# A change to a kernel

A Trainium2 kernel in raw Bass. Each change is traced through the code before it is run; then its result is given, and at the end why.

## The inputs

From the reference program:

~~~python
kernel_name = 'mk_seq_postln_d1_jaxref_r8_cdbf9e'
_drawn_inputs = setup_inputs
def setup_inputs(seed: int=0):
    np.random.seed(seed)
    _w = jnp.asarray
    def _L0_attn_setup():
        import jax, jax.numpy as jnp
        import numpy as np
        N_HEADS = 16
        HEAD_DIM = 64
        DIM = 128
        BATCH = 2
        SEQ = 256
        key = jax.random.key(seed)
        ks = jax.random.split(key, 6)
        hd = N_HEADS * HEAD_DIM
        scale_in = 1.0 / np.sqrt(DIM)
        scale_out = 1.0 / np.sqrt(hd)
        return {'x': jax.random.normal(ks[0], (BATCH, SEQ, DIM), dtype=jnp.float32), 'Wq': jax.random.normal(ks[1], (DIM, hd), dtype=jnp.float32) * scale_in, 'Wk': jax.random.normal(ks[2], (DIM, hd), dtype=jnp.float32) * scale_in, 'Wv': jax.random.normal(ks[3], (DIM, hd), dtype=jnp.float32) * scale_in, 'Wo': jax.random.normal(ks[4], (hd, DIM), dtype=jnp.float32) * scale_out, 'bo': jnp.zeros((DIM,), dtype=jnp.float32)}
    _L0_attn_in = _L0_attn_setup()
    def _L0_ffn_setup():
        import jax, jax.numpy as jnp
        import numpy as np
        TOP_K = 2
        key = jax.random.key(seed)
        k1, k2, k3, k4 = jax.random.split(key, 4)
        B, S, H, F, E = (2, 256, 128, 352, 8)
        hidden_states = jax.random.normal(k1, (B, S, H), dtype=jnp.float32)
        wqkv = jax.random.normal(k2, (3 * E, H), dtype=jnp.float32) * 0.02
        w1 = jax.random.normal(k3, (E, 2 * F, H), dtype=jnp.float32) * 0.02
        w2 = jax.random.normal(k4, (E, H, F), dtype=jnp.float32) * 0.02
        return {'hidden_states': hidden_states, 'wqkv': wqkv, 'w1': w1, 'w2': w2}
    _L0_ffn_in = _L0_ffn_setup()
    _d = {'L0_attn_x': _L0_attn_in['x'], 'L0_attn_Wq': _L0_attn_in['Wq'], 'L0_attn_Wk': _L0_attn_in['Wk'], 'L0_attn_Wv': _L0_attn_in['Wv'], 'L0_attn_Wo': _L0_attn_in['Wo'], 'L0_attn_bo': _L0_attn_in['bo'], 'L0_ffn_wqkv': _L0_ffn_in['wqkv'], 'L0_ffn_w1': _L0_ffn_in['w1'], 'L0_ffn_w2': _L0_ffn_in['w2']}
    _x0 = _d['L0_attn_x']
    _d['L0_attn_x'] = jax.random.normal(jax.random.fold_in(jax.random.key(seed), 1), (2, 1024, 128), dtype=_x0.dtype)
    del _x0
    return _d
def setup_inputs(seed=0):
    import zlib
    import numpy as np
    out = dict(_drawn_inputs(seed))
    spreads = {'L0_attn_bo': (0.0, 0.1)}
    factors = {'L0_ffn_wqkv': 8.0, 'L0_ffn_w1': 8.0, 'L0_ffn_w2': 8.0}
    for name, (base, spread) in spreads.items():
        noise = np.random.default_rng([zlib.crc32(name.encode()), seed]).standard_normal(out[name].shape)
        drawn = base * np.exp(spread * noise) if base else spread * noise
        out[name] = jnp.asarray(drawn.astype(out[name].dtype))
    for name, factor in factors.items():
        out[name] = (out[name] * factor).astype(out[name].dtype)
    return out
~~~

## The kernel

This version passes the check below. Parts that the changes do not touch are left out, as marked.

~~~python
from contextlib import ExitStack
import concourse.bass as bass
from concourse import mybir
ALU = mybir.AluOpType
ACT = mybir.ActivationFunctionType
AX = mybir.AxisListType
F32 = mybir.dt.float32
F32R = mybir.dt.float32r
F16 = mybir.dt.float16
I32 = mybir.dt.int32
P = 128
B, S, D = 2, 1024, 128
H, HD = 16, 64
E, F = 8, 352
T = B * S // P
TB = S // P
PAIRS = B * H // 2
VW = 2 * HD + 1
EPS = 1e-5
SCALE = HD ** -0.5
EXP_BIAS = 4.0
V_TOP = 32768.0
QK_TOP = 4096.0
XW_TOP = 16384.0
MAX_UNIT = 32768.0
QK_UNIT = QK_TOP / (D * XW_TOP * XW_TOP)
V_UNIT = V_TOP / (D * XW_TOP * XW_TOP)
CH = 8
PCH = 2 * CH
HALF = PAIRS // 2
LEAD_S = 3
LEAD_M = 14
PRO_MISC = 9
PRO_V = T
assert LEAD_M + 2 == PRO_V
JOBS = {0: ("values", 0), 1: ("maxima", 1), 2: ("project", 0), 4: ("project", 1), 6: ("project", 2), 8: ("project", 3),
        10: ("maxima", 0), 11: ("turn", 0), 12: ("add", 0), 13: ("turn", 1), 14: ("add", 1), 15: ("values", 1)}
FRONT_JOBS = {(9, 15): ("turnx", 0), (10, 9): ("turnx", 1), (10, 15): ("mix", 0), (11, 0): ("mix", 1), (13, 0): ("rank", 0)}
FRONT_WORK = (("vector", 9, 0, "statistics", 0), ("vector", 9, 0, "statistics", 1), ("vector", 9, 1, "statistics", 2),
              ("vector", 9, 2, "spread", 0), ("vector", 9, 2, "spread", 1),
              ("pool", 9, 5, "widen", 0), ("vector", 9, 6, "halve", 0),
              ("pool", 9, 9, "root", 0), ("pool", 9, 9, "root", 1), ("pool", 9, 10, "root", 2), ("pool", 9, 11, "root", 3),
              ("scalar", 9, 12, "apply", 0), ("scalar", 9, 14, "apply", 1), ("scalar", 10, 1, "apply", 2), ("scalar", 10, 4, "apply", 3),
              ("scalar", 10, 7, "rows", 0), ("scalar", 10, 10, "rows", 1), ("scalar", 10, 13, "rows", 2), ("scalar", 11, 1, "rows", 3),
              ("pool", 11, 5, "multiply", 0), ("vector", 11, 7, "top", 0), ("pool", 11, 11, "subtract", 0),
              ("vector", 11, 11, "sums", 0), ("vector", 11, 12, "invert", 0), ("pool", 11, 13, "values", 0),
              ("vector", 11, 15, "sums", 1), ("pool", 12, 3, "ratio", 0), ("vector", 12, 2, "best", 0),
              ("pool", 12, 6, "margin", 0), ("pool", 12, 6, "match", 0), ("vector", 12, 6, "first", 0),
              ("pool", 12, 10, "match", 1), ("vector", 12, 9, "second", 0), ("pool", 12, 13, "match", 2),
              ("vector", 12, 12, "first", 1), ("pool", 13, 0, "match", 3), ("pool", 13, 0, "count", 0),
              ("pool", 13, 1, "share", 0), ("vector", 13, 2, "total", 0), ("pool", 13, 5, "share", 1),
              ("vector", 13, 5, "weight", 0), ("pool", 13, 6, "over", 0), ("vector", 13, 6, "tally", 0),
              ("pool", 13, 9, "summed", 0), ("vector", 13, 8, "tally", 1), ("pool", 13, 12, "place", 0),
              ("vector", 13, 11, "where", 0), ("pool", 13, 15, "where", 1), ("pool", 15, 9, "passed", 0),
              ("vector", 15, 10, "owner", 0), ("pool", 15, 14, "owner", 1))
SEND_AT = {divmod(PCH * 14 + (8 * n) // 3, PCH): n for n in range(12)}
LATE_WORK = {0: (("values", 0),), 1: (("sums", 1), ("ratio", 0), ("best", 0), ("margin", 0)),
             2: (("match", 0), ("first", 0), ("match", 1)), 3: (("second", 0), ("match", 2), ("first", 1)),
             4: (("match", 3), ("count", 0)), 5: (("share", 0), ("total", 0)), 6: (("share", 1), ("weight", 0)),
             7: (("over", 0), ("tally", 0), ("summed", 0)), 8: (("tally", 1), ("place", 0)),
             9: (("where", 0), ("where", 1)), 10: (("passed", 0), ("owner", 0), ("owner", 1))}
LATE_RANK = 6
LATE_LOGITS = 3
LATE_SEND = 8
FRONT_SCALAR = {(11, 10): "products", (12, 5): "logits"}
PIECES = ((0, 3), (3, 6), (6, 8))
PAD = 4
NBB = T + E - 1
ROW = D + 2
NOWHERE = 1 << 20
F_CHUNKS = [(0, 128), (128, 128), (256, 96)]
def jobs_of(pp):
    def has(kind, k):
        if kind == "project":
            return pp + 2 < PAIRS
        if kind == "maxima":
            return k == 1 or pp + 1 < PAIRS
        if kind == "values":
            return pp < HALF
        return pp > 0
    own = {slot: job for slot, job in JOBS.items() if has(*job)}
    own.update({slot: job for (pair, slot), job in FRONT_JOBS.items() if pair == pp})
    left = [(slot, *own[slot]) for slot in sorted(own)]
    return {slot: (kind, k, number) for number, (slot, kind, k) in enumerate(left)}
def first_job(pp):
    return PRO_MISC + sum(len(jobs_of(i)) for i in range(pp))
def front_job(kind, k):
    for (pair, slot), job in FRONT_JOBS.items():
        if job == (kind, k):
            return first_job(pair) + jobs_of(pair)[slot][2]
def projected(pp):
    return first_job(pp) + 1 + max(number for kind, _, number in jobs_of(pp).values() if kind == "project")
def spreads(a, pairs):
    return 96 * pairs - (64 if a == 0 else 0)
def value_tile(j):
    batch, j = divmod(j, 2 * TB)
    h, i = divmod(j, TB)
    return batch * TB + i, h
class Front:
    def __init__(self, nc, ctx, y, v):
        sb = lambda name, shape, dt: ctx.enter_context(nc.sbuf_tensor(name, shape, dt))
        sem = lambda name: ctx.enter_context(nc.semaphore(name))
        self.y = y
        first_values = v
        end = 4 * E * F
        self.w1 = first_values[:, 0:end].bitcast(F32).rearrange("p (e f) -> p e f", e=E)
        self.x1T = first_values[:, end:end + 2 * S].bitcast(F32)
        end += 2 * S
        self.prod = first_values[:, end:end + 2 * TB * E * E].bitcast(F32).rearrange("p (t e f) -> p t e f", e=E, f=E)
        end += 2 * TB * E * E
        self.pv = first_values[:, end:end + 2 * TB * E * E].bitcast(F32).rearrange("p (t e f) -> p t e f", e=E, f=E)
        self.stats = sb("stats", [P, T, 6], F32)
        self.mv = sb("mv", [P, T, 2], F32)
        self.rstd = sb("rstd", [P, T], F32)
        self.square = sb("square", [P, T], F32)
        self.shift = sb("shift", [P, T], F32)
        self.wg = sb("wg", [P, 3 * E], F32)
        self.mixed = sb("mixed", [P, TB, 3 * E], F32)
        self.g = sb("g", [P, 8, TB, E], F32)
        self.one = sb("one", [P, 5, TB], F32)
        self.rank = sb("rank", [P, E], F32)
        self.hot = sb("hot", [P, 2, TB, E], F32)
        self.chosen = sb("chosen", [P, PAD + TB, E], F32)
        self.cum = sb("cum", [P, 2, PAD + TB, E], F32)
        self.before = sb("before", [P, P], F32)
        self.ones = sb("ones", [P, P], F32)
        self.steps128 = sb("steps128", [P, TB], F32)
        self.block_no = sb("block_no", [P, NBB], F32)
        self.below = sb("below", [P, E, E], F32)
        self.ranked = sb("ranked", [P, TB * E + E], F32)
        self.over = sb("over", [P, E, TB], F32)
        self.tally = sb("tally", [P, 3, E], F32)
        self.summed = sb("summed", [P, E, E], F32)
        self.place = sb("place", [P, TB, E], F32)
        self.picked = sb("picked", [P, 2, TB, E], F32)
        self.where = sb("where", [P, 2, TB], F32)
        self.where_i = sb("where_i", [P, B, 2, TB], I32)
        self.passed = sb("passed", [1, NBB, E], F32)
        self.owner = sb("owner", [1, NBB], F32)
        self.owner_i = sb("owner_i", [1, B * NBB], I32)
        self.rows = [sb("rows0", [P, 2, TB, ROW], F32)]
        self.s_wg, self.s_w1, self.s_const, self.s_gexp = sem("s_wg"), sem("s_w1"), sem("s_const"), sem("s_gexp")
        self.s_chain = {"vector": sem("s_vector_chain"), "pool": sem("s_pool_chain")}
        self.s_part = [{"vector": sem("s_vector_part"), "pool": sem("s_pool_part"), "scalar": sem("s_scalar_part")},
                       {"vector": sem("s_late_part")}]
        self.s_sent = [sem("s_sent0"), sem("s_sent1")]
        self.steps = {"vector": 0, "pool": 0}
    def then(self, engine, name, ins):
        self.steps[name] += 1
        ins.then_inc(self.s_chain[name], 1)
        engine.wait_ge(self.s_chain[name], self.steps[name])
    def number(self, kind, k):
        return [work[3:] for work in FRONT_WORK].index((kind, k))
    def parts_before(self, b, name, number):
        if b == 1:
            return number - self.number("multiply", 0)
        return sum(work[0] == name for work in FRONT_WORK[:number])
    def wait_before(self, engine, b, number):
        for name, done in self.s_part[b].items():
            before = self.parts_before(b, name, number)
            if before:
                engine.wait_ge(done, before)
    def wait_part(self, engine, b, kind, k):
        number = self.number(kind, k)
        name = FRONT_WORK[number][0] if b == 0 else "vector"
        engine.wait_ge(self.s_part[b][name], self.parts_before(b, name, number + 1))
FRONT_CONSTANTS = 9
def front_constant(nc, pool, f, k):
    if k == 0:
        nc.gpsimd.memset(f.ones[:], 1.0).then_inc(f.s_const, 1)
    if k == 1:
        pool.wait_ge(f.s_const, 1)
        nc.gpsimd.affine_select(out=f.before[:], in_=f.ones[:], compare_op=ALU.is_gt, fill=0.0, base=0,
                                pattern=[[1, P]], channel_multiplier=-1).then_inc(f.s_const, 1)
    if k == 2:
        nc.gpsimd.memset(f.below[:], 1.0).then_inc(f.s_const, 1)
    if k == 3:
        pool.wait_ge(f.s_const, 3)
        nc.gpsimd.affine_select(out=f.below[:], in_=f.below[:], compare_op=ALU.is_gt, fill=0.0, base=0,
                                pattern=[[1, E], [-1, E]], channel_multiplier=0).then_inc(f.s_const, 1)
    if k == 4:
        nc.gpsimd.iota(f.steps128[:], pattern=[[P, TB]], base=0, channel_multiplier=0,
                       allow_small_or_imprecise_dtypes=True).then_inc(f.s_const, 1)
    if k == 5:
        nc.gpsimd.iota(f.block_no[:], pattern=[[1, NBB]], base=0, channel_multiplier=0,
                       allow_small_or_imprecise_dtypes=True).then_inc(f.s_const, 1)
    if k == 6:
        nc.gpsimd.iota(f.rank[:], pattern=[[-1, E]], base=E, channel_multiplier=0,
                       allow_small_or_imprecise_dtypes=True).then_inc(f.s_const, 1)
    if k == 7:
        nc.gpsimd.memset(f.chosen[:, 0:PAD, :], 0.0).then_inc(f.s_const, 1)
    if k == 8:
        nc.gpsimd.memset(f.cum[:, :, 0:PAD, :], 0.0).then_inc(f.s_const, 1)
def row_ids(nc, f, b, done):
    for k in range(2):
        nc.gpsimd.iota(f.rows[b][:, k, :, D:D + 1].rearrange("p t c -> p (t c)").bitcast(I32), pattern=[[2 * P, TB]],
                       base=2 * S * b + k, channel_multiplier=2).then_inc(done, 1)
HALF_ONE = 0x5F3759DF
REFINED = 3
def root_of(nc, unit, then, f, tiles, step):
    variance, root, square = f.mv[:, tiles, 1], f.rstd[:, tiles], f.square[:, tiles]
    if step == 0:
        return unit.tensor_scalar(root.bitcast(I32), square.bitcast(I32), -1.0, float(HALF_ONE), ALU.mult, ALU.add)
    then(unit.tensor_tensor(square, root, root, ALU.mult))
    then(unit.tensor_tensor(square, square, variance, ALU.mult))
    then(unit.tensor_scalar(square, square, -0.5, 1.5, ALU.mult, ALU.add))
    return unit.tensor_tensor(root, root, square, ALU.mult)
def halve_of(nc, f, tiles):
    return nc.vector.tensor_scalar(f.square[:, tiles].bitcast(I32), f.mv[:].bitcast(I32)[:, tiles, 1], 1, None,
                                   ALU.logical_shift_right)
def shift_of(nc, unit, then, f, tiles):
    then(unit.tensor_tensor(f.shift[:, tiles], f.mv[:, tiles, 0], f.rstd[:, tiles], ALU.mult))
    return unit.tensor_scalar(f.shift[:, tiles], f.shift[:, tiles], -1.0, None, ALU.mult)
def statistics_of(nc, f, tiles):
    for t in tiles:
        ins = nc.vector.bn_stats(f.stats[:, t, :], f.y[:, t, :])
    return ins
def spread_of(nc, f, tiles):
    for t in tiles:
        ins = nc.vector.bn_aggr(f.mv[:, t, :], f.stats[:, t, :])
    return ins
def front_part(nc, engine, name, f, b, kind, k):
    unit = nc.gpsimd if name == "pool" else nc.vector
    then = lambda ins: f.then(engine, name, ins)
    tiles = slice(b * TB, (b + 1) * TB)
    full = [P, TB, E, E]
    across = lambda x: x.unsqueeze(3).broadcast_to(full)
    along = lambda x: x.unsqueeze(2).broadcast_to(full)
    each = lambda x: x.unsqueeze(2).broadcast_to([P, x.shape[1], E])
    both = lambda x: x.unsqueeze(1).broadcast_to([P, 2, TB, E])
    ranks = f.rank[:].unsqueeze(1).broadcast_to([P, TB, E])
    g, one, hot, prod = f.g, f.one, f.hot, f.prod
    def compared(out, left, right, op):
        if name == "vector":
            return unit.tensor_tensor(out, left, right, op)
        then(unit.tensor_tensor(out, left, right, ALU.subtract))
        return unit.tensor_scalar(out, out, 0.0, None, op)
    f.wait_before(engine, b, f.number(kind, k))
    if kind == "statistics":
        last = statistics_of(nc, f, range(b * TB + PIECES[k][0], b * TB + PIECES[k][1]))
    if kind == "spread":
        last = spread_of(nc, f, range(b * TB + 4 * k, b * TB + 4 * k + 4))
    if kind == "widen":
        last = unit.tensor_scalar(f.mv[:, tiles, 1], f.mv[:, tiles, 1], EPS, None, ALU.add)
    if kind == "halve":
        last = halve_of(nc, f, tiles)
    if kind == "root":
        last = root_of(nc, unit, then, f, tiles, k)
        if k == REFINED:
            then(last)
            last = shift_of(nc, unit, then, f, tiles)
    if kind == "apply":
        for t in range(b * TB + 2 * k, b * TB + 2 * k + 2):
            if name == "scalar":
                last = nc.scalar.activation(f.y[:, t, :], f.y[:, t, :], ACT.Identity, bias=f.shift[:, t:t + 1],
                                            scale=f.rstd[:, t:t + 1])
                continue
            last = unit.tensor_scalar(f.y[:, t, :], f.y[:, t, :], f.rstd[:, t:t + 1], f.shift[:, t:t + 1],
                                      ALU.mult, ALU.add)
    if kind == "rows":
        slot, half = divmod(k, 2)
        src = f.y[:, b * TB + 4 * half:b * TB + 4 * half + 4, :]
        dst = f.rows[b][:, slot, 4 * half:4 * half + 4, 0:D]
        last = nc.scalar.copy(dst, src) if name == "scalar" else unit.tensor_copy(dst, src)
    if kind == "multiply":
        last = unit.tensor_tensor(prod, across(f.mixed[:, :, 0:E]), along(f.mixed[:, :, E:2 * E]), ALU.mult)
    if kind == "top":
        last = unit.tensor_reduce(g[:, 0], prod, AX.X, ALU.max)
    if kind == "subtract":
        last = unit.tensor_tensor(prod, prod, across(g[:, 0]), ALU.subtract)
    if kind == "values":
# ... lines 272 to 318 left out
    if kind == "weight":
        last = unit.tensor_reduce(f.rows[b][:, :, :, D + 1], f.picked[:], AX.X, ALU.add)
    if kind == "over":
        totals = f.ranked[:, TB * E:TB * E + E]
# ... lines 323 to 346 left out
def front_at(nc, engine, name, f, pp, s):
    for on, pair, step, kind, k in FRONT_WORK:
        if (on, pair, step) == (name, pp, s):
            front_part(nc, engine, name, f, 0, kind, k)
def send_row(nc, f, io, b, n):
    t, slot = divmod(n, 2)
    nc.gpsimd.indirect_dma_start(
        io["sorted"][:, :], bass.IndirectOffsetOnAxis(f.where_i[:, b, slot, t:t + 1], 0),
        f.rows[b][:, slot, t, :], None).then_inc(f.s_sent[b], 16)
def front_mix(nc, f, out, tiles):
    for i in tiles:
        mm = nc.tensor.matmul(out[:, i * 3 * E:(i + 1) * 3 * E], f.x1T[:, i * P:(i + 1) * P], f.wg[:], start=True, stop=True)
    return mm
def front_rank(nc, f, out):
    nc.tensor.matmul(out[:, 0:TB * E], f.before[:], f.chosen[:, PAD:, :].rearrange("p t e -> p (t e)"),
                     start=True, stop=False)
    nc.tensor.matmul(out[:, 0:TB * E], f.ones[:], f.cum[:, 0, PAD - 1:PAD + TB - 1, :].rearrange("p t e -> p (t e)"),
                     start=False, stop=True)
    return nc.tensor.matmul(out[:, TB * E:TB * E + E], f.ones[:], f.cum[:, 0, PAD + TB - 1, :], start=True, stop=True)
def front_exp(nc, act, f, b, kind):
    f.wait_part(act, b, "subtract" if kind == "products" else "margin", 0)
    part = f.prod if kind == "products" else f.g[:, 4]
    nc.scalar.activation(part, part, ACT.Exp).then_inc(f.s_gexp, 1)
def attention(nc, io, mem):
    f = mem["front"]
    with ExitStack() as ctx:
        sb = lambda name, shape, dt: ctx.enter_context(nc.sbuf_tensor(name, shape, dt))
        sem = lambda name: ctx.enter_context(nc.semaphore(name))
# ... lines 375 to 402 left out
        sps = ctx.enter_context(nc.psum_tensor("sps", [P, 2, 1024], F32))
        mps = ctx.enter_context(nc.psum_tensor("mps", [P, 1024], F32))
        pair_bank = ctx.enter_context(nc.psum_tensor("pair_bank", [P, 2, 512], F32))
        ops, misc = pair_bank[:, 0, :], pair_bank[:, 1, :]
        early_mps = [mps[:], pair_bank[:].rearrange("p n c -> p (n c)")]
        O = ops[:, 0:4 * (HD + 1)].rearrange("p (q c) -> p q c", c=HD + 1)
# ... lines 409 to 434 left out
        def _(sp):
            def spread_head(par, a, hi=hi, lo=lo):
                r = slice(HD * a, HD * a + HD)
                for dst, src in ((q_hh[0:HD, par, a, :], hi[r, 0, :]), (q_hh[HD:P, par, a, :], hi[r, 0, :]),
                                 (q_lm[0:HD, par, a, :], lo[r, 0, :]), (k_hl[0:HD, par, a, :], hi[r, 1, :]),
                                 (k_hl[HD:P, par, a, :], lo[r, 1, :]), (k_h1[0:HD, par, a, :], hi[r, 1, :])):
                    sp.dma_start(dst, src).then_inc(s_head[a], 16)
# ... lines 442 to 459 left out
            for pp in range(PAIRS):
# ... lines 461 to 472 left out
                if pp == 1:
                    sp.wait_ge(s_pad, 2)
                    sp.dma_start(io["sorted"].rearrange("(n p) c -> p n c", p=P),
                                 mem["pad"][:].unsqueeze(1).broadcast_to([P, B * NBB, ROW])).then_inc(mem["s_padded"], 16)
                if pp in (9, 10, 11, 12):
                    sp.wait_ge(s_pv, PCH * HALF)
# ... lines 479 to 521 left out
            def three_products(out, a, b):
                a_hi, a_lo = a
                b_hi, b_lo = b
                nc.tensor.matmul(out, a_hi, b_hi, start=True, stop=False)
                nc.tensor.matmul(out, a_hi, b_lo, start=False, stop=False)
                return nc.tensor.matmul(out, a_lo, b_hi, start=False, stop=True)
            def values_of(j, out):
                t, h = value_tile(j)
                x, w = slice(t * P, (t + 1) * P), slice(h * 512, (h + 1) * 512)
                return three_products(out, (xT_hi[:, x], xT_lo[:, x]), (w_hi[:, 2, w], w_lo[:, 2, w]))
            def early_values(j):
                if j >= 4:
                    pe.wait_ge(s_v32, j - 3)
                else:
                    pe.wait_ge(s_used, 5 + j)
                values_of(j, sps[:, j // 2 % 2, j % 2 * 512:(j % 2 + 1) * 512]).then_inc(s_vps, 1)
            def project(pp, k, out):
                batch, it = divmod(pp, HALF)
                x = slice(batch * S + k % 2 * 512, batch * S + k % 2 * 512 + 512)
                w = slice(it * P, (it + 1) * P)
                return three_products(out, (w_hi[:, k // 2, w], w_lo[:, k // 2, w]), (xT_hi[:, x], xT_lo[:, x]))
            def turn_maxima(a, job, items):
                pe.wait_ge(s_mx, items)
                pe.wait_ge(s_used, job)
                nc.tensor.transpose(misc[0:TB, 0:P], mx[:, a, :], mem["ident"][:]).then_inc(s_misc, 1)
            def turn_output(par, half, job, units):
                pe.wait_ge(s_oevac, units)
                pe.wait_ge(s_used, job)
                for q in range(4):
                    mm = nc.tensor.transpose(misc[:, q * P:(q + 1) * P], mem["ao"][:, par, 4 * half + q, :],
                                             mem["ident"][:])
                mm.then_inc(s_misc, 1)
            def turn_tokens(half, job):
                f.wait_part(pe, 0, "apply", 2 * half + 1)
                pe.wait_ge(s_used, job)
                for q in range(4):
                    mm = nc.tensor.transpose(misc[:, q * P:(q + 1) * P], mem["y"][:, 4 * half + q, :], mem["ident"][:])
                mm.then_inc(s_misc, 1)
            def project_output(par, job, loads):
                pe.wait_ge(s_wo, loads)
                pe.wait_ge(s_used, job)
                for q in range(4):
                    mm = nc.tensor.matmul(misc[:, q * P:(q + 1) * P], aoT[:, q, :], mem["wo"][:, par, :],
                                          start=True, stop=True)
                mm.then_inc(s_misc, 1)
# ... lines 567 to 659 left out
        def _(act):
            def exps(n):
                act.wait_ge(s_scores, n + 1)
                nc.scalar.activation(p32[:, n % 4, :], sps[:, n % 2, :], ACT.Exp, bias=EXP_BIAS, scale=escale[:, 0:1])
                nc.scalar.activation(ph[:, n % 4, :], sps[:, n % 2, :], ACT.Exp, bias=EXP_BIAS,
                                     scale=escale[:, 0:1]).then_inc(s_exp, 1)
            def send_max(par, a, jobs, sent):
                act.wait_ge(s_used, jobs)
                if sent:
                    act.wait_ge(s_negm, sent)
                act.dma_start(q_lm[HD:HD + 1, par, a, :], negm[:, a, :]).then_inc(s_negm, 16)
            def round_piece(k, job, pairs, src=misc[:], hi=hi):
                if pairs and k == 0:
                    for a in range(2):
                        act.wait_ge(s_head[a], spreads(a, pairs))
                act.wait_ge(s_misc, job + 1)
                nc.scalar.activation(hi[:, k // 2, k % 2 * 512:(k % 2 + 1) * 512], src, ACT.Copy,
                                     scale=QK_UNIT).then_inc(s_hi, 1)
            def take_turned(job):
                act.wait_ge(s_misc, job + 1)
                nc.scalar.activation(aoT[:].rearrange("p q t -> p (q t)"), misc[:], ACT.Copy,
                                     scale=vinv[:, 0:1]).then_inc(s_used, 1)
            def value_rows(j):
                t, h = value_tile(j)
                return v[:, t, h * H // 2:(h + 1) * H // 2, 0:HD]
            def early_high_values(j):
                act.wait_ge(s_vps, j + 1)
                if j >= 4:
                    act.wait_ge(s_vlo, j - 3)
                src = sps[:, j // 2 % 2, j % 2 * 512:(j % 2 + 1) * 512]
                nc.scalar.activation(value_rows(j), src.rearrange("p (h c) -> p h c", c=HD), ACT.Copy,
                                     scale=V_UNIT).then_inc(s_vhi, 1)
                nc.scalar.activation(v32[:, j % 4, :], src, ACT.Copy, scale=V_UNIT).then_inc(s_v32, 1)
            def high_values(j, job):
                act.wait_ge(s_misc, job + 1)
                nc.scalar.activation(value_rows(j), misc[:].rearrange("p (h c) -> p h c", c=HD), ACT.Copy,
                                     scale=V_UNIT).then_inc(s_vhi, 1)
            def high_weights(k):
                nc.scalar.activation(w_hi[:, k, :], w_raw[k], ACT.Copy, scale=scales[:, k + 1:k + 2]).then_inc(s_whi, 1)
# ... lines 699 to 717 left out
            act.wait_ge(s_xlo, 2)
            act.wait_ge(s_scaled, 2)
            for n in range(LEAD_S):
                if n == 2:
                    act.wait_ge(s_vlo, PRO_V)
                exps(n)
            value = PRO_V
            for pp in range(PAIRS):
                par = pp % 2
                jobs, job = jobs_of(pp), first_job(pp)
                for s in range(PCH):
                    kind, k, number = jobs.get(s - 1, (None, 0, 0))
                    if kind == "maxima":
                        send_max(par if k else 1 - par, k, job + number + 1, 32 * pp + (16 if k else 32))
                    if PCH * pp + s + LEAD_S < PAIRS * PCH:
                        exps(PCH * pp + s + LEAD_S)
                    kind, k, number = jobs.get(s, (None, 0, 0))
                    if kind == "project":
                        round_piece(k, job + number, pp + 2)
                    if kind == "turn":
                        take_turned(job + number)
                    if kind == "values":
                        high_values(value, job + number)
                        value += 1
                    front_at(nc, act, "scalar", f, pp, s)
                    if (pp, s) in FRONT_SCALAR:
                        front_exp(nc, act, f, 0, FRONT_SCALAR[pp, s])
            act.wait_ge(s_negm, 16 * 2 * PAIRS)
        @block.gpsimd
        def _(pool):
            def low_parts(n):
                pool.wait_ge(s_exp, n + 1)
                nc.gpsimd.tensor_tensor(pl[:, n % 4, :], p32[:, n % 4, :], ph[:, n % 4, :],
                                        ALU.subtract).then_inc(s_subp, 1)
            nc.gpsimd.memset(mem["ident"][:], 0.0).then_inc(s_zero, 1)
            pool.wait_ge(s_zero, 1)
            nc.gpsimd.affine_select(out=mem["ident"][:], in_=mem["ident"][:], compare_op=ALU.not_equal, fill=1.0,
                                    base=0, pattern=[[-1, P]], channel_multiplier=1).then_inc(s_ident, 1)
            nc.gpsimd.memset(mem["pad"][:], 0.0).then_inc(s_pad, 1)
            pool.wait_ge(s_pad, 1)
            nc.gpsimd.memset(mem["pad"][:, D:D + 1].bitcast(I32), NOWHERE).then_inc(s_pad, 1)
            pool.wait_ge(s_pad, 2)
            nc.gpsimd.memset(k_h1[HD:HD + 1], MAX_UNIT).then_inc(s_init, 1)
            pool.wait_ge(s_init, 1)
            for k in range(FRONT_CONSTANTS):
                front_constant(nc, pool, f, k)
            row_ids(nc, f, 0, mem["s_ids"])
            def early_low_values(j):
                t, h = value_tile(j)
                rows = v[:, t, h * H // 2:(h + 1) * H // 2, :]
                pool.wait_ge(s_v32, j + 1)
                nc.gpsimd.tensor_tensor(rows[:, :, HD + 1:VW], v32[:, j % 4, :].rearrange("p (h c) -> p h c", c=HD),
                                        rows[:, :, 0:HD], ALU.subtract).then_inc(s_vlo, 1)
            pool.wait_ge(s_bound, 2)
            pool.wait_ge(s_w[2], 16)
            nc.gpsimd.tensor_scalar(w32[:], w_raw[2], scales[:, 3:4], None, ALU.mult).then_inc(s_wv32, 1)
            pool.wait_ge(s_whi, 3)
            pool.wait_ge(s_wv32, 1)
            nc.gpsimd.tensor_tensor(w_lo[:, 2, :], w32[:], w_hi[:, 2, :], ALU.subtract).then_inc(s_wvlo, 1)
            pool.wait_ge(s_x, 16)
            pool.wait_ge(s_bo, 16)
            nc.gpsimd.tensor_tensor(mem["y"][:], mem["y"][:], bo[:].unsqueeze(1).broadcast_to([P, T, D]),
                                    ALU.add).then_inc(s_xbo, 1)
            for j in range(PRO_V):
                early_low_values(j)
            for pp in range(PAIRS):
                for s in range(PCH):
                    low_parts(PCH * pp + s)
                    if (pp, s) == (11, 5):
                        pool.wait_ge(s_used, front_job("mix", 1) + 1)
                    if (pp, s) == (13, 6):
                        pool.wait_ge(s_used, front_job("rank", 0) + 1)
                    front_at(nc, pool, "pool", f, pp, s)
                    if (pp, s) in SEND_AT:
                        if SEND_AT[pp, s] == 0:
                            pool.wait_ge(mem["s_padded"], 16)
                            pool.wait_ge(mem["s_ids"], 2)
                            f.wait_part(pool, 0, "rows", 3)
                            f.wait_part(pool, 0, "weight", 0)
                            f.wait_part(pool, 0, "where", 1)
                        send_row(nc, f, io, 0, SEND_AT[pp, s])
        @block.vector
        def _(dve):
            def reduce_max(item):
                pp, i = divmod(item, PCH)
                dve.wait_ge(s_maxmm, item + 1)
                src = early_mps[item % 2] if item < LEAD_M else mps[:]
                nc.vector.tensor_reduce(mx[:, i // TB, i % TB:i % TB + 1], src, AX.X, ALU.max).then_inc(s_mx, 1)
            def low_values(j):
                t, h = value_tile(j)
                rows = v[:, t, h * H // 2:(h + 1) * H // 2, :]
                dve.wait_ge(s_vhi, j + 1)
                nc.vector.scalar_tensor_tensor(
                    out=rows[:, :, HD + 1:VW], in0=misc[:].rearrange("p (h c) -> p h c", c=HD), scalar=V_UNIT,
                    in1=rows[:, :, 0:HD], op0=ALU.mult, op1=ALU.subtract)\
                    .then_inc(s_used, 1)
            def rest_of_piece(k, pieces, src=misc[:], hi=hi, lo=lo):
                dve.wait_ge(s_hi, pieces)
                cols = slice(k % 2 * 512, (k % 2 + 1) * 512)
                nc.vector.scalar_tensor_tensor(out=lo[:, k // 2, cols], in0=src, scalar=QK_UNIT,
                                               in1=hi[:, k // 2, cols], op0=ALU.mult,
                                               op1=ALU.subtract).then_inc(s_used, 1)
            def negate_maxima(a, job, sent):
                if sent is not None:
                    dve.wait_ge(s_negm, sent)
                dve.wait_ge(s_misc, job + 1)
                nc.vector.tensor_scalar(negm[:, a, :], misc[0:TB, 0:P], -1.0 / MAX_UNIT, None,
                                        ALU.mult).then_inc(s_used, 1)
            def add_output(pp, half, job):
                dve.wait_ge(s_misc, job + 1)
                tiles = slice(pp // HALF * TB + 4 * half, pp // HALF * TB + 4 * half + 4)
                y = mem["y"][:, tiles, :]
                nc.vector.tensor_tensor(y, misc[:].rearrange("p (q d) -> p q d", q=4), y, ALU.add).then_inc(s_used, 1)
            def normalise(par, a, half, unit):
                dve.wait_ge(s_pv, 4 * unit + 4)
                nc.vector.reciprocal(rec[:], O[:, :, HD]).then_inc(s_rec, 1)
                dve.wait_ge(s_rec, unit + 1)
                nc.vector.tensor_tensor(mem["ao"][:, par, 4 * half:4 * half + 4, a * HD:(a + 1) * HD], O[:, :, 0:HD],
                                        rec[:].unsqueeze(2).broadcast_to([P, 4, HD]),
                                        ALU.mult).then_inc(s_oevac, 1)
            def take_front(kind, half, job):
                dve.wait_ge(s_misc, job + 1)
                if kind == "turnx":
                    nc.vector.tensor_copy(f.x1T[:, 512 * half:512 * half + 512], misc[:]).then_inc(s_used, 1)
                if kind == "mix":
                    nc.vector.tensor_copy(f.mixed[:, 4 * half:4 * half + 4, :].rearrange("p t c -> p (t c)"),
                                          misc[:, half * 12 * E:(half + 1) * 12 * E]).then_inc(s_used, 1)
                if kind == "rank":
                    nc.vector.tensor_copy(f.ranked[:], misc[:, 0:TB * E + E]).then_inc(s_used, 1)
                dve.wait_ge(s_used, job + 1)
            def low_inputs(batch):
                x = slice(batch * S, (batch + 1) * S)
                dve.wait_ge(s_xhi, batch + 1)
                nc.vector.scalar_tensor_tensor(out=xT_lo[:, x], in0=xT[:, x], scalar=scales[:, 0:1], in1=xT_hi[:, x],
                                               op0=ALU.mult, op1=ALU.subtract).then_inc(s_xlo, 1)
            def low_weights(k):
                dve.wait_ge(s_whi, k + 1)
                nc.vector.scalar_tensor_tensor(out=w_lo[:, k, :], in0=w_raw[k], scalar=scales[:, k + 1:k + 2],
                                               in1=w_hi[:, k, :], op0=ALU.mult, op1=ALU.subtract).then_inc(s_wlo, 1)
            nc.vector.memset(v[:, :, :, HD:HD + 1].rearrange("p t h o -> p (t h) o"), 1.0).then_inc(s_ones, 1)
            for column, loaded, part in ((1, s_w[0], w_raw[0]), (0, s_xT, xT), (2, s_w[1], w_raw[1]), (3, s_w[2], w_raw[2])):
                dve.wait_ge(loaded, 16)
                nc.vector.tensor_reduce(tops[:, column:column + 1], part, AX.X, ALU.max,
                                        apply_absolute_value=True).then_inc(s_top, 1)
            nc.vector.memset(ones4[:], 1.0).then_inc(s_four, 1)
            dve.wait_ge(s_ones, 1)
            dve.wait_ge(s_topT, 1)
            nc.vector.tensor_reduce(highest[:], misc[0:4, 0:P], AX.X, ALU.max).then_inc(s_high, 1)
            dve.wait_ge(s_high, 1)
            dve.wait_ge(s_ident, 1)
            nc.vector.tensor_scalar(spread_tops[:], mem["ident"][0:4, 0:4], highest[:, 0:1], None,
                                    ALU.mult).then_inc(s_high, 1)
            dve.wait_ge(s_alltop, 1)
# ... lines 871 to 928 left out
def mixture(nc, io, mem):
    f = mem["front"]
    YB = 16
    FINAL = NBB + 8
    PARTS = 8 + REFINED
    with ExitStack() as ctx:
        sb = lambda name, shape, dt: ctx.enter_context(nc.sbuf_tensor(name, shape, dt))
        sem = lambda name: ctx.enter_context(nc.semaphore(name))
        y = mem["y"]
        f.rows.append(sb("rows1", [P, 2, TB, ROW], F32))
        aoT = sb("aoT2", [P, 2, 512], F32)
        w1 = f.w1
# ... lines 941 to 943 left out
        w2 = sb("w2", [P, E, 3, D], F32)
        xb = sb("xb", [P, NBB, ROW], F32)
        x_hi = sb("x_hi", [P, 2, P], F32R)
        x_lo = sb("x_lo", [P, 2, P], F32R)
# ... lines 948 to 952 left out
        bank = ctx.enter_context(nc.psum_tensor("bank", [P, 8, 512], F32))
# ... lines 954 to 961 left out
        s_turn, s_taken, s_mixmm, s_mixed = sem("s_turn"), sem("s_taken"), sem("s_mixmm"), sem("s_mixed")
        s_rank, s_ranked, s_ids = sem("s_rank"), sem("s_ranked"), sem("s_ids1")
        s_spread, s_root, s_shifted, s_rows1 = sem("s_spread"), sem("s_root"), sem("s_shifted"), sem("s_rows1")
        s_normed = [sem("s_normed_act"), sem("s_normed_dve")]
# ... lines 966 to 981 left out
            def fetch_block(i):
                sp.dma_start(xb[:, i % NBB, :], io["sorted"][i * P:(i + 1) * P, :]).then_inc(s_xb[i % NBB], 16)
            def fetch_home(k):
                sp.dma_start(back[:, 4 * k:4 * k + 4], io["home"][4 * k * 2 * P:(4 * k + 4) * 2 * P, :].rearrange(
                    "(t p s) d -> p t s d", p=P, s=2)).then_inc(s_back[k], 16)
            out = io["out"].rearrange("b (t p) d -> p (b t) d", p=P)
            def store(k):
                sp.wait_ge(s_final, min(4 * k + 4, T - 2))
                if k == 3:
                    sp.wait_ge(s_final_dve, 1)
                sp.dma_start(out[:, 4 * k:4 * k + 4, :], y[:, 4 * k:4 * k + 4, :]).then_inc(s_out, 16)
# ... lines 993 to 1033 left out
            def turn_block(i):
                pe.wait_ge(s_xb[i % NBB], 16 * (i // NBB) + 16)
                if i >= 2:
                    pe.wait_ge(s_xlo, i - 1)
                nc.tensor.transpose(x_of(i), xb[:, i % NBB, 0:D], mem["ident"][:]).then_inc(s_xt, 1)
            def hidden(i, owner_of):
                pe.wait_ge(s_xlo, i + 1)
                if i >= 2:
                    pe.wait_ge(s_he, i - 1)
                for out, o in ((a_of(i), 0), (g_of(i), F)):
                    w_hi = w1_hi[:, bass.ds(owner_of, 1), o:o + F].rearrange("p e f -> p (e f)")
                    w_lo = w1_lo[:, bass.ds(owner_of, 1), o:o + F].rearrange("p e f -> p (e f)")
                    nc.tensor.matmul(out, x_hi[:, i % 2, :], w_hi, start=True, stop=False)
                    nc.tensor.matmul(out, x_hi[:, i % 2, :], w_lo, start=False, stop=False)
                    mm = nc.tensor.matmul(out, x_lo[:, i % 2, :], w_hi, start=False, stop=True)
                mm.then_inc(s_h, 1)
            def turn_hidden(i):
                pe.wait_ge(s_he, i + 1)
                if i >= 1:
                    pe.wait_ge(s_heT, i)
                for c, (off, n) in enumerate(F_CHUNKS):
                    tr = nc.tensor.transpose(heT_bank[0:n, c * P:(c + 1) * P], he[:, i % 2, off:off + n], mem["ident"][:])
                tr.then_inc(s_het, 1)
# ... lines 1057 to 1090 left out
        def _(act):
            def high_weights(e):
                nc.scalar.copy(w1_hi[:, e, :], w1[:, e, :]).then_inc(s_whi, 1)
# ... lines 1094 to 1100 left out
                high_weights(e)
            act.wait_ge(s_spread, 1)
            nc.scalar.activation(f.rstd[:, TB:], f.mv[:, TB:, 1], ACT.Sqrt, bias=EPS).then_inc(s_root, 1)
            act.wait_ge(s_shifted, 1)
            for t in range(TB, TB + 4):
                ins = nc.scalar.activation(y[:, t, :], y[:, t, :], ACT.Identity, bias=f.shift[:, t:t + 1],
                                           scale=f.rstd[:, t:t + 1])
            ins.then_inc(s_normed[0], 1)
            for half in range(2):
                act.wait_ge(s_turn, half + 1)
                nc.scalar.copy(f.x1T[:, half * 512:(half + 1) * 512], tps[:, half, :]).then_inc(s_taken, 1)
            act.wait_ge(s_mixmm, 1)
            nc.scalar.copy(f.mixed[:].rearrange("p t c -> p (t c)"), mps).then_inc(s_mixed, 1)
            front_exp(nc, act, f, 1, "products")
            def take_block(i):
                act.wait_ge(s_xt, i + 1)
                if i >= 2:
                    act.wait_ge(s_h, i - 1)
                nc.scalar.copy(x_hi[:, i % 2, :], x_of(i)).then_inc(s_xhi, 1)
            def silus(i):
                act.wait_ge(s_h, i + 1)
                if i >= 2:
                    act.wait_ge(s_he, i - 1)
                nc.scalar.activation(silu[:, i % 2, :], a_of(i), ACT.Silu).then_inc(s_silu, 1)
            def take_hidden(i):
                act.wait_ge(s_het, i + 1)
                if i >= 2:
                    act.wait_ge(s_ymm, i - 1)
                nc.scalar.copy(heT[:, i % 2, 0:2 * P], heT_bank[:, 0:2 * P])
                nc.scalar.copy(heT[0:F - 2 * P, i % 2, 2 * P:], heT_bank[0:F - 2 * P, 2 * P:]).then_inc(s_heT, 1)
            def weigh(i):
                act.wait_ge(s_ymm, i + 1)
                if i >= YB:
                    act.wait_ge(s_gone[(i - YB) % NBB], 16 * ((i - YB) // NBB + 1))
                nc.scalar.activation(yb[:, i % YB, :], y_bank, ACT.Copy,
                                     scale=xb[:, i % NBB, D + 1:D + 2]).then_inc(s_yb, 1)
            def apply_norm(t):
                act.wait_ge(s_ready, 1)
                nc.scalar.activation(y[:, t, :], y[:, t, :], ACT.Identity, bias=f.shift[:, t:t + 1],
                                     scale=f.rstd[:, t:t + 1]).then_inc(s_final, 1)
            take_block(0)
            take_block(1)
            for i in range(B * NBB + 2):
                if i < B * NBB:
                    silus(i)
                if i + 2 < B * NBB:
                    take_block(i + 2)
                if 1 <= i < B * NBB + 1:
                    take_hidden(i - 1)
                if i >= 2:
                    weigh(i - 2)
                if i == LATE_LOGITS:
                    front_exp(nc, act, f, 1, "logits")
                if FINAL + PARTS <= i < FINAL + PARTS + TB // 2:
                    apply_norm(2 * (i - FINAL - PARTS))
                    apply_norm(2 * (i - FINAL - PARTS) + 1)
            for k in (2, 3):
                act.wait_ge(s_spread, k)
                nc.scalar.activation(f.rstd[:, 4 * k:4 * k + 4], f.mv[:, 4 * k:4 * k + 4, 1], ACT.Sqrt,
                                     bias=EPS).then_inc(s_root, 1)
            for k in (2, 3):
                act.wait_ge(s_shifted, k)
                for t in range(4 * k, 4 * k + (4 if k == 2 else 2)):
                    nc.scalar.activation(y[:, t, :], y[:, t, :], ACT.Identity, bias=f.shift[:, t:t + 1],
                                         scale=f.rstd[:, t:t + 1]).then_inc(s_final, 1)
        @block.gpsimd
        def _(pool):
            for n in range(len(SEND_AT), 2 * TB):
                send_row(nc, f, io, 0, n)
            row_ids(nc, f, 1, s_ids)
            for slot in range(2):
                for half in range(2):
                    pool.wait_ge(s_normed[half], 1)
                    nc.gpsimd.tensor_copy(f.rows[1][:, slot, 4 * half:4 * half + 4, 0:D],
                                          y[:, TB + 4 * half:TB + 4 * half + 4, :]).then_inc(s_rows1, 1)
            def send_rows():
                pool.wait_ge(s_ids, 2)
                pool.wait_ge(s_rows1, 4)
                f.wait_part(pool, 1, "weight", 0)
                f.wait_part(pool, 1, "where", 1)
                for n in range(2 * TB):
                    send_row(nc, f, io, 1, n)
            for i in range(B * NBB):
                if i == LATE_SEND:
                    send_rows()
                pool.wait_ge(s_yb, i + 1)
                nc.gpsimd.indirect_dma_start(
                    io["home"][:, :], bass.IndirectOffsetOnAxis(xb[:, i % NBB, D:D + 1].bitcast(I32), 0),
                    yb[:, i % YB, :], None, bounds_check=2 * T * P - 1, oob_is_err=False).then_inc(s_gone[i % NBB], 16)
        @block.vector
        def _(dve):
            def add_output(half):
                tiles = slice(TB + 4 * half, TB + 4 * half + 4)
                dve.wait_ge(s_wout, half + 1)
                f.then(dve, "vector", nc.vector.tensor_tensor(y[:, tiles, :], bank[:, 3 + half, :].rearrange(
                    "p (q d) -> p q d", q=4), y[:, tiles, :], ALU.add))
            def low_weights(e):
                dve.wait_ge(s_whi, e + 1)
                nc.vector.tensor_tensor(w1_lo[:, e, :], w1[:, e, :], w1_hi[:, e, :], ALU.subtract).then_inc(s_wlo, 1)
            then = lambda ins: f.then(dve, "vector", ins)
            part = lambda kind, k=0: front_part(nc, dve, "vector", f, 1, kind, k)
            def factors(tiles, n):
                dve.wait_ge(s_root, n)
                then(nc.vector.reciprocal(f.rstd[:, tiles], f.rstd[:, tiles]))
                then(nc.vector.scalar_tensor_tensor(out=f.shift[:, tiles], in0=f.mv[:, tiles, 0], scalar=-1.0,
                                                    in1=f.rstd[:, tiles], op0=ALU.mult, op1=ALU.mult))
            def apply_here(tiles):
                for t in tiles:
                    ins = nc.vector.tensor_scalar(y[:, t, :], y[:, t, :], f.rstd[:, t:t + 1], f.shift[:, t:t + 1],
                                                  ALU.mult, ALU.add)
                return ins
            low_weights(0)
            add_output(0)
            then(statistics_of(nc, f, range(TB, TB + 4)))
            add_output(1)
            then(statistics_of(nc, f, range(TB + 4, T)))
            spread_of(nc, f, range(TB, T)).then_inc(s_spread, 1)
            low_weights(1)
            factors(slice(TB, T), 1)
            nc.vector.tensor_copy(f.square[:, 0:1], f.shift[:, TB:TB + 1]).then_inc(s_shifted, 1)
            apply_here(range(TB + 4, T)).then_inc(s_normed[1], 1)
            for e in range(2, E):
                low_weights(e)
            dve.wait_ge(s_mixed, 1)
            part("multiply")
            part("top")
            part("subtract")
            def take_ranks():
                dve.wait_ge(s_rank, 1)
                nc.vector.tensor_copy(f.ranked[:], rank_bank).then_inc(s_ranked, 1)
                dve.wait_ge(s_ranked, 1)
            def split_block(i):
                dve.wait_ge(s_xhi, i + 1)
                nc.vector.tensor_tensor(x_lo[:, i % 2, :], x_of(i), x_hi[:, i % 2, :], ALU.subtract).then_inc(s_xlo, 1)
            def gated(i):
                dve.wait_ge(s_silu, i + 1)
                if i >= 2:
                    dve.wait_ge(s_het, i - 1)
                nc.vector.tensor_tensor(he[:, i % 2, :], silu[:, i % 2, :], g_of(i), ALU.mult).then_inc(s_he, 1)
            def final_part(b, step):
                if step < 4:
                    k, slot = 2 * b + step // 2, step % 2
                    group = slice(4 * k, 4 * k + 4)
                    dve.wait_ge(s_back[k], 16)
                    f.then(dve, "vector", nc.vector.tensor_tensor(y[:, group, :], y[:, group, :], back[:, group, slot, :], ALU.add))
                if step in (4, 5):
                    k = 2 * b + step - 4
                    then(statistics_of(nc, f, range(4 * k, 4 * k + 4)))
                if step == 6:
                    then(spread_of(nc, f, range(b * TB, (b + 1) * TB)))
                if step >= 7:
                    if step == 7:
                        then(nc.vector.tensor_scalar(f.mv[:, b * TB:(b + 1) * TB, 1], f.mv[:, b * TB:(b + 1) * TB, 1],
# ... lines 1254 to 1283 left out
def bass_transformer_layer_moe(nc, x, xT, Wq, Wk, Wv, Wo, bo, wqkvT, w1T, w2T, out):
    io = dict(x=x, xT=xT, Wq=Wq, Wk=Wk, Wv=Wv, Wo=Wo, bo=bo, wqkvT=wqkvT, w1T=w1T, w2T=w2T, out=out)
    io["sorted"] = nc.dram_tensor("sorted", [B * NBB * P, ROW], F32, kind="Internal").ap()
    io["home"] = nc.dram_tensor("home", [2 * T * P, D], F32, kind="Internal").ap()
    with ExitStack() as ctx:
        sb = lambda name, shape, dt: ctx.enter_context(nc.sbuf_tensor(name, shape, dt))
        mem = {
            "pad": sb("pad", [P, ROW], F32),
            "s_padded": ctx.enter_context(nc.semaphore("s_padded")),
            "ident": sb("ident", [P, P], F32),
# ... lines 1294 to 1298 left out
            "s_ids": ctx.enter_context(nc.semaphore("s_ids")),
# ... lines 1300 to 1304 left out
def kernel(L0_attn_x, L0_attn_Wq, L0_attn_Wk, L0_attn_Wv, L0_attn_Wo, L0_attn_bo, L0_ffn_wqkv, L0_ffn_w1, L0_ffn_w2):
# ... lines 1306 to 1319 left out
    for name, a in ins.items():
        a = np.ascontiguousarray(a)
        arrays[f"in_{name}"] = a
        args.append(nc.dram_tensor(f"in_{name}", a.shape, mybir.dt.from_np(a.dtype), kind="ExternalInput").ap())
    args.append(nc.dram_tensor("out_0", (B, S, D), F32, kind="ExternalOutput").ap())
# ... lines 1325 to 1328 left out
~~~

## The check

Each version is built for the chip and then run in the instruction-level simulator with its race detector on. The run must end, and the outputs must be finite and agree with the reference within bounds. A version can fail by a data race, a semaphore race, a deadlock, NaN or inf, wrong values, a read of memory that it has not written, or a refusal by the build. The simulator fills memory that was never written with NaN and refuses most reads of bytes that still belong to an earlier tile.

## Change 1, to the kernel above

~~~diff
--- before.py
+++ after.py
@@ -66,7 +66,7 @@
 PIECES = ((0, 3), (3, 6), (6, 8))
 PAD = 4
 NBB = T + E - 1
-ROW = D + 2
+ROW = D + 16
 NOWHERE = 1 << 20
 F_CHUNKS = [(0, 128), (128, 128), (256, 96)]
 def jobs_of(pp):
~~~

### Trace

1. The single hunk sets ROW from D + 2 = 130 to D + 16 = 144. It touches `pad` [P, ROW], `rows0` and `rows1` [P, 2, TB, ROW], `xb` [P, NBB, ROW], DRAM `sorted` [B*NBB*P, ROW], and the DMAs that carry full rows. No semaphore, PSUM bank, wait or loop count uses ROW.

2. Sizes. TB = 8 and NBB = 16 + 8 - 1 = 23. `rows0` goes from 2*8*130*4 = 8320 bytes to 9216, which is +896, and `rows1` grows the same. `pad` goes from 520 to 576, +56. `xb` goes from 11960 to 13248, +1288. During attention the growth is 952 bytes per partition; in mixture it is 3136. Several allocations are left out (in attention, mixture and the top function), so no total can be formed. The growth is small, and a refusal for space cannot be derived from the printed lines.

3. Do the row shapes still agree at each DMA? The pad store writes `io["sorted"].rearrange("(n p) c -> p n c", p=P)` with c = 144 from `pad` broadcast to [P, 46, 144], so they match. `send_row` moves `f.rows[b][:, slot, t, :]`, 144 floats, into `sorted` rows of 144. `fetch_block` moves 128 rows of 144 into `xb[:, i % NBB, :]`. The row pitch is 576 bytes on both sides of each. Element alignment holds, since all are 4-byte types. Shapes are closed.

4. Do the fixed columns still mean the same? The id sits at D:D+1 in `row_ids`, in `pad`'s NOWHERE memset and in the index `xb[:, i % NBB, D:D + 1]`. The weight sits at D + 1 in `kind == "weight"` and in `weigh`. Transpose reads `xb[..., 0:D]`. All are expressed through D, so none moves to the wrong column.

5. Who writes columns 130..143 of each buffer before a full-row read?
   `pad`: `nc.gpsimd.memset(mem["pad"][:], 0.0)` covers all 144 columns, `s_pad` reaches 1, then the id memset brings it to 2. SP waits `s_pad` 2. The pad source is fully written.
   `sorted`: the pad DMA covers all 46*128 rows at 144 columns. The first send waits `s_padded` 16, the full completion count, so the initial zeros have landed.

6. The same question for `rows0`. Its printed writers are: `rows`, into `f.rows[b][:, slot, 4*half:4*half+4, 0:D]`, columns 0..127; `row_ids`, into `D:D + 1`, column 128; `weight`, into `[..., D + 1]`, column 129. For slot 0, t 0 those cover 130 floats. With the old ROW = 130 that was the entire row, which explains why the original could be sent whole. With 144, columns 130..143 have no printed writer. The constants list (k = 0..8) has `ones`, `before`, `below`, `steps128`, `block_no`, `rank`, `chosen` and `cum`, and no memset of `rows`. Parts of `front_part` are left out, but the kinds there compute routing values, and the diff adds no writer.

7. Does anything read those columns? SEND_AT gives n = 0 at divmod(16*14 + 0, 16) = (14, 0). Pool waits for `s_padded`, `s_ids` 2, `rows` 3, `weight` 0 and `where` 1, then issues the indirect DMA with source `f.rows[0][:, 0, 0, :]`: 128 partitions, 144 floats each. Floats 130..143 are 56 bytes per partition that were never written. The waits cover only the writers of columns 0..129. The middle send n = 6 (slot 0, t 3) and the last of the batch, n = 15 (slot 1, t 7), have the same gap.

8. Could the bytes be covered by an older allocation? `rows0` is its own `sb("rows0", ...)` in Front, and Front's aliases into `v` are only `w1`, `x1T`, `prod` and `pv`. So no named writer reaches its tail. `rows1` is allocated in mixture, possibly over attention's freed space; its tail has no writer either, and `send_rows` reads it at i == LATE_SEND.

9. Would the garbage affect the output? It lands in `sorted` columns 130..143 and then in `xb`, whose printed consumers take 0:D, D:D+1 and D+1:D+2. Arithmetic never uses the tail, so the final values would remain right. The fault is the read itself, which the check names as a failure.

10. Ordering. Every wait and increment is unchanged, and the wider DMAs run under the same completion waits. `xb` slots keep disjoint 576-byte strides. No new race or deadlock follows.

11. Weighing: the unwritten tail of `rows0` is read at pair 14, slot 0 on every schedule. Space is an open but unsupported alternative, and a pass is possible only if a copy of unused unwritten bytes is tolerated. The forecast is a read of memory never written, at the first `send_row`.

Verdict before the run: it reads memory that it has not written, or goes out of bounds (chance of passing: 13 in 100).

### Result

The version read memory that it had not written, or went out of bounds.

~~~text
RuntimeError: Attempt to read data for sbuf tensor rows0 (id: 42) accessed memory that's partially uninitialized
~~~

## Trying a fix

Steps 6 and 7 found it: `rows0` in the message is the buffer whose columns 130 to 143 no printed line writes before `send_row` reads full rows. A repair that keeps the full-row sends must write that tail, in `rows1` too (step 8), before the sends; `row_ids` serves both batches.

~~~diff
--- before.py
+++ after.py
@@ -193,4 +193,5 @@
         nc.gpsimd.memset(f.cum[:, :, 0:PAD, :], 0.0).then_inc(f.s_const, 1)
 def row_ids(nc, f, b, done):
+    nc.gpsimd.memset(f.rows[b][:, :, :, D + 2:ROW].rearrange("p k t c -> p (k t) c"), 0.0).then_inc(done, 1)
     for k in range(2):
         nc.gpsimd.iota(f.rows[b][:, k, :, D:D + 1].rearrange("p t c -> p (t c)").bitcast(I32), pattern=[[2 * P, TB]],
@@ -792,5 +793,5 @@
                         if SEND_AT[pp, s] == 0:
                             pool.wait_ge(mem["s_padded"], 16)
-                            pool.wait_ge(mem["s_ids"], 2)
+                            pool.wait_ge(mem["s_ids"], 3)
                             f.wait_part(pool, 0, "rows", 3)
                             f.wait_part(pool, 0, "weight", 0)
@@ -1175,5 +1176,5 @@
                                           y[:, TB + 4 * half:TB + 4 * half + 4, :]).then_inc(s_rows1, 1)
             def send_rows():
-                pool.wait_ge(s_ids, 2)
+                pool.wait_ge(s_ids, 3)
                 pool.wait_ge(s_rows1, 4)
                 f.wait_part(pool, 1, "weight", 0)
~~~

The memset fills columns 130 to 143 of all 16 rows per partition, and both sends now wait for 3 increments, the memset and two iotas. Columns do not overlap the other writers. No space is added, and the failing version already got past the build. The remaining risk is a left-out line that counts on 2 increments, or a later full-row reader; both look unlikely. Chance of passing: 90 in 100.

The patched version passed the check.

The pass confirms that the written tail removes the refused read and that 3 increments let both batches' sends go; it was not run on a chip. The patch cures the read that the check refuses and keeps the 144-float rows; its zeros replace bytes that no printed line uses, so by those lines no output value changes. Each send's new count covers just the added memset and the two iotas, all on Pool. The forecast guessed that no left-out line counts on 2; the run showed no trouble from one. The `rows1` hunk was not tested alone.

## Why change 1 failed

The deciding rule comes from the check: a DMA's read of SBUF bytes that were never written is refused, whatever is done with the bytes afterwards. Before the change, `ROW = D + 2` protected these lines, since the writers of `0:D`, `D:D + 1` and `D + 1` filled each row exactly.

On a chip the tail would carry stray bytes through `sorted` into `xb`, where the printed consumers take only `0:D`, `D:D + 1` and `D + 1:D + 2`. The code therefore points to the checker alone objecting; a chip was not run.

The trace in hindsight. The forecast was right, and steps 6 and 7 decided it. Step 3 is wrong that the row pitch is 576 bytes on both sides of each DMA: the row length is what matches, while the source of the pad store repeats one row with a step of 0. Step 6 rested partly on left-out lines of `front_part`, and step 2 left the space total open. The message settles the first, since `rows0` did have an unwritten part. The failing version had already been built and was stopped by a read, and the patched version with the same `ROW` passed, which settles the space doubt. The `rows1` tail of step 8 was not reached in the failing run, but the patched version fills it too.

To carry over. When a row or pitch constant is widened, list the columns each writer of the buffer covers and compare them with every read that reaches the added columns, by a DMA or by an engine, even if no later arithmetic uses them.
